# A change to a kernel

A Trainium2 kernel in Tile for eight cores. Each change is traced through the code before it is run; then its result is given, and at the end why.

## The inputs

From the reference program:

~~~python
kernel_name = 'mk_xattn_ffn_d1_seqx_r2_e29240'
~~~

The reference program's inputs, by name, type and shape, before any split over the cores:

~~~text
x: bfloat16 [16, 224, 512]
ctx_1024: bfloat16 [16, 750, 512]
L0_xattn_Wq: bfloat16 [512, 512]
L0_xattn_bq: bfloat16 [512]
L0_xattn_Wk: bfloat16 [512, 512]
L0_xattn_bk: bfloat16 [512]
L0_xattn_Wv: bfloat16 [512, 512]
L0_xattn_bv: bfloat16 [512]
L0_xattn_Wo: bfloat16 [512, 512]
L0_xattn_bo: bfloat16 [512]
L0_ffn_w_gate: bfloat16 [1408, 512]
L0_ffn_w_up: bfloat16 [1408, 512]
L0_ffn_w_down: bfloat16 [512, 1408]
~~~

## The kernel

This version passes the check below. Parts that the changes do not touch are left out, as marked.

~~~python
import math
from contextlib import ExitStack
from concourse import bass, mybir
from concourse.masks import make_identity
from concourse.kernels.custom_comms.mesh import tile_mesh_allgather_device
BF = mybir.dt.bfloat16
F32 = mybir.dt.float32
I16 = mybir.dt.int16
I32 = mybir.dt.int32
A = mybir.AluOpType
AF = mybir.ActivationFunctionType
AX = mybir.AxisListType
NB, SQ, SK, D = 2, 224, 750, 512
TP = 112
KP = 125
NKT = 6
# ... lines 17 to 24 stand in the diff
def input_shard_spec():
    all8 = ("core_a", "core_b", "hbm")
    quad = ("core_a", "core_b")
# ... lines 28 to 33 stand in the diff
    }
def bcast(ap, n):
    return ap.unsqueeze(2).broadcast_to([ap.shape[0], ap.shape[1], n])
def kernel(tc, ins, outs):
    nc = tc.nc
    out = outs[0]
    PS = bass.MemoryType.PSUM
    with ExitStack() as stack:
        open_pool = lambda **k: stack.enter_context(tc.tile_pool(**k))
        cp = open_pool(name="const", bufs=1)
        wp = open_pool(name="work", bufs=2)
        psS = open_pool(name="pS", bufs=2, space=PS)
        psA = open_pool(name="pA", bufs=1, space=PS)
        psG = open_pool(name="pG", bufs=3, space=PS)
        early = ExitStack()
        ep = early.enter_context(tc.tile_pool(name="early", bufs=1))
        wnat = {}
        ctx = [ep.tile([KP, NKT, D], BF, name=f"ctx{b}") for b in range(NB)]
        xs = [cp.tile([TP, 2, D], BF, name=f"xin{b}") for b in range(NB)]
        cview = [ins["ctx_1024"][b].rearrange("(t p) d -> p t d", p=KP) for b in range(NB)]
        xview = [ins["x"][b].rearrange("(t p) d -> p t d", p=TP) for b in range(NB)]
        def load_w(name, eng, half):
            if name not in wnat:
                wnat[name] = ep.tile([128, 4, D], BF, name=f"nat_{name}")
# ... lines 58 to 64 stand in the diff
        load_b(0, "bq", nc.scalar)
        load_b(1, "bk", nc.scalar)
        nc.sync.dma_start(out=ctx[0][:, 0:2, :], in_=cview[0][:, 0:2, :])
        nc.sync.dma_start(out=ctx[0][:, 2:4, :], in_=cview[0][:, 2:4, :])
        load_w("Wk", nc.scalar, 0)
        nc.sync.dma_start(out=ctx[0][:, 4:6, :], in_=cview[0][:, 4:6, :])
        load_w("Wq", nc.sync, 0)
        load_w("Wv", nc.sync, 0)
        load_w("Wv", nc.sync, 1)
        W = ep.tile([128, I + IH], BF, name="Wffn")
        wg, wu, wd = ins["L0_ffn_w_gate"], ins["L0_ffn_w_up"], ins["L0_ffn_w_down"]
        Wgu = W[:, 0:I].rearrange("p (t c) -> p t c", c=128)
        nc.sync.dma_start(out=Wgu[:, 0:5, :], in_=wg[0:640, :].rearrange("(t p) c -> p t c", p=128))
        nc.sync.dma_start(out=Wgu[0:64, 5, :], in_=wg[640:704, :])
        nc.sync.dma_start(out=Wgu[64:128, 5, :], in_=wu[0:64, :])
        load_w("Wk", nc.sync, 1)
        load_w("Wq", nc.sync, 1)
        nc.sync.dma_start(out=Wgu[:, 6:11, :], in_=wu[64:704, :].rearrange("(t p) c -> p t c", p=128))
# ... lines 83 to 100 stand in the diff
        nc.vector.memset(mhalf[:], -0.5)
        tasks = []
        def T(eng, fn, *deps, acq=(), rel=(), at=0, mode="full", lag=0):
            t = dict(eng=eng, fn=fn, deps=list(deps), acq=acq, rel=rel, at=at, mode=mode, lag=lag, id=len(tasks), users=[])
            for d in t["deps"]:
                d["users"].append(t)
            tasks.append(t)
            return t
        def order(slots):
            for t in reversed(tasks):
                t["rank"] = min(t["eng"].values()) + t["lag"] + max((u["rank"] + 150 for u in t["users"]), default=0)
            free = dict(slots)
            clock = {e: 0.0 for e in ("PE", "ACT", "DVE", "Pool", "SP")}
            mode = "full"
            left, done, out_, rels = list(tasks), {}, [], []
            while left:
                best = None
                for t in left:
                    if any(d["id"] not in done for d in t["deps"]):
                        continue
                    for e, ns in t["eng"].items():
                        ready = t["at"]
                        for d in t["deps"]:
                            end, de = done[d["id"]]
                            ready = max(ready, end + d["lag"] + (180 if de != e else (0 if e == "PE" else 127)))
                        start = max(ready, max(clock.values()) if e == "ALL" else clock[e])
                        if e == "ALL":
# ... lines 128 to 144 left out
                        key = (when, -t["rank"], t["id"])
# ... lines 146 to 150 left out
                _, t, e, fin, when = best
# ... lines 152 to 165 left out
                else:
                    clock[e] = fin
                    if e == "PE":
                        mode = t["mode"]
# ... lines 170 to 174 left out
        ENG = {"DVE": nc.vector, "ACT": nc.scalar, "Pool": nc.gpsimd}
        def evac(e, o, i):
            (nc.vector.tensor_copy if e == "DVE" else nc.scalar.copy)(o, i)
# ... lines 178 to 184 left out
        def ev32(n):
            return {"DVE": 70 + 1.04 * n, "ACT": act_ns(n)}
        def ev16(n):
            return {"DVE": 60 + 0.53 * n, "ACT": act_ns(n)}
        def mm(cols):
            return {"PE": cols / 1.95}
        R = {}
        WT, ctxTt, WTt = {}, {}, {}
        def transpose_w(name, o, at):
            if name not in WT:
                WT[name] = cp.tile([128, 4, D], BF, name=f"T_{name}")
            key = ("w", name, o)
            def pe(e):
                R[key] = ps = psG.tile([128, 4, 2, 128], BF, name="g")
                for o2 in range(2):
                    for c in range(4):
                        nc.tensor.transpose(ps[:, c, o2, :], wnat[name][:, o + o2, c * 128:(c + 1) * 128], ident[:])
            p = T(mm(8 * 128), pe, acq=("G",), at=at)
            q = T(ev16(1024), lambda e: evac(e, WT[name][:, :, o * 128:(o + 2) * 128], R.pop(key)[:].rearrange("p c o k -> p c (o k)")), p, rel=("G",))
            WTt[name, o] = WTt[name, o + 1] = q
        ctxT = cp.tile([128, 4, NB * SK], BF, name="ctxT")
        def transpose_ctx(b, t, at):
            key = ("c", b, t)
            def pe(e):
                R[key] = ps = psG.tile([128, 4, 2, 128], BF, name="g")
                for t2 in range(2):
                    for c in range(4):
                        nc.tensor.transpose(ps[:, c, t2, :KP], ctx[b][:, t + t2, c * 128:(c + 1) * 128], ident[:KP, :KP])
            def ev(e):
                evac(e, ctxT[:, :, b * SK + t * KP: b * SK + (t + 2) * KP].rearrange("p c (t k) -> p c t k", k=KP), R.pop(key)[:, :, :, :KP])
            p = T(mm(8 * 125), pe, acq=("G",), at=at)
            ctxTt[b, t] = T(ev16(1000), ev, p, rel=("G",))
        def layernorm(src, dst, cost, *deps, at=0):
            k = len(tasks)
            st = wp.tile([TP, 6], F32, name=f"ln_st{k}", bufs=1)
            mv = wp.tile([TP, 2], F32, name=f"ln_mv{k}", bufs=1)
            rs = wp.tile([TP, 1], F32, name=f"ln_rs{k}", bufs=1)
            def stats(e):
                nc.vector.bn_aggr(mv[:], st[:])
                nc.vector.tensor_scalar(rs[:], mv[:, 1:2], 1e-5, None, A.add)
            a = T({"DVE": 602}, lambda e: nc.vector.bn_stats(st[:], src()), *deps, at=at)
            b = T({"DVE": 272}, stats, a)
            c = T({"Pool": 505}, lambda e: nc.gpsimd.tensor_tensor(rs[:], rs[:], mhalf[:TP, :1], A.pow), b)
            return T({"DVE": cost}, lambda e: nc.vector.tensor_scalar(dst(), src(), mv[:, 0:1], rs[:], A.subtract, A.mult), c)
# ... lines 229 to 235 stand in the diff
            xnT[b] = wp.tile([128, 4, 2 * TP], BF, name=f"xnT{b}", bufs=1)
            ln = [layernorm(lambda t=t: xs[b][:, t, :], lambda t=t: xn[:, t, :], 210, at=at) for t in range(2)]
            def pe(e):
                R["x", b] = ps = psG.tile([128, 4, 2, TP], BF, name="g")
                for t in range(2):
                    for c in range(4):
                        nc.tensor.transpose(ps[:, c, t, :], xn[:, t, c * 128:(c + 1) * 128], ident[:TP, :TP])
            p = T(mm(8 * TP), pe, *ln, acq=("G",))
            xnTt[b] = T(ev16(896), lambda e: evac(e, xnT[b][:], R.pop(("x", b))[:].rearrange("p c t k -> p c (t k)")), p, rel=("G",))
        def proj_q(b, o):
            def pe(e):
                R["q", b, o] = pq = psG.tile([128, SQ], F32, name="g")
                for c in range(4):
                    nc.tensor.matmul(pq[:], WT["Wq"][:, c, o * 128:(o + 1) * 128], xnT[b][:, c, :], start=(c == 0), stop=(c == 3))
            p = T(mm(4 * SQ), pe, WTt["Wq", o], xnTt[b], bias_p, acq=("G",))
            Qt[b, o] = T({"DVE": 358, "ACT": act_ns(SQ)}, lambda e: biased(e, QT[:, o, b * SQ:(b + 1) * SQ], R.pop(("q", b, o))[:], biasT[:, o:o + 1]), p, bias_t, rel=("G",))
        def proj_k(b, o):
            Kt[b, o] = []
            for n in range(2):
                s = b * SK + n * 375
                def pe(e, s=s):
                    R["k", o, s] = pk = psG.tile([128, 375], F32, name="g")
                    for c in range(4):
                        nc.tensor.matmul(pk[:], WT["Wk"][:, c, o * 128:(o + 1) * 128], ctxT[:, c, s:s + 375], start=(c == 0), stop=(c == 3))
                p = T(mm(1500), pe, WTt["Wk", o], ctxTt[b, 2 * n], ctxTt[b, 2 * n + 2], bias_p, acq=("G",))
                Kt[b, o].append(T(
# ... lines 262 to 265 left out
            def pe(e):
                R["v", i] = pv = psG.tile([KP, D], F32, name="g")
                for c in range(4):
                    nc.tensor.matmul(pv[:], ctxT[:, c, i * KP:(i + 1) * KP], WT["Wv"][:, c, :], start=(c == 0), stop=(c == 3))
# ... lines 270 to 272 left out
        every = cp.tile([128, 8, SLOT], BF, name="every")
        w_am = ep.tile([128, nblk], F32, name="w_am")
        w_sc = ep.tile([128, nblk], F32, name="w_sc")
        w_rs = ep.tile([128, nblk], F32, name="w_rs")
        Wfq = ep.tile([128, I + IH], BF, name="W_q")
        Wb = W[:, :].rearrange("p (b k) -> p b k", k=16)
        def quant_weights(j, at):
            n3 = 44
            sl = slice(j * n3, (j + 1) * n3)
            am, sc, rs = w_am[:, sl], w_sc[:, sl], w_rs[:, sl]
            key = ("wq", j)
            def scales(e):
                nc.vector.tensor_scalar(sc, am, 1.0 / 6.0, 1e-12, A.mult, A.max)
                nc.vector.reciprocal(rs, sc)
                nc.vector.tensor_scalar(rs, rs, 1.0 - 2.0 ** -20, None, A.mult)
            def scaled(e):
                R[key] = (ep.tile([128, n3, 16], F32, name="w_v", bufs=2), ep.tile([128, n3, 16], F32, name="w_e", bufs=2))
                nc.vector.tensor_tensor(R[key][0][:], Wb[:, sl, :], bcast(rs, 16), A.mult)
            def rounded(e):
                v, g = R[key]
                nc.gpsimd.tensor_tensor(v[:], v[:], g[:], A.add)
                nc.gpsimd.tensor_tensor(v[:], v[:], g[:], A.subtract)
                nc.gpsimd.tensor_tensor(Wfq[:, j * 704:(j + 1) * 704].rearrange("p (b k) -> p b k", k=16), v[:], bcast(sc, 16), A.mult)
            a = T({"DVE": 802}, lambda e: nc.vector.tensor_reduce(am, Wb[:, sl, :], AX.X, A.max, apply_absolute_value=True), at=at)
            a = T({"DVE": 782}, scales, a)
            a = T({"DVE": 802}, scaled, a, acq=("W",))
            a = T({"DVE": 435}, lambda e: nc.vector.tensor_scalar(R[key][1][:].bitcast(I32), R[key][0][:].bitcast(I32), 0x7F800000, None, A.bitwise_and), a)
            a = T({"DVE": 435}, lambda e: nc.vector.tensor_scalar(R[key][1][:], R[key][1][:], 1.0, 1.5 * 2.0 ** 22, A.max, A.mult), a)
# ... lines 301 to 323 stand in the diff
                key = ("P", b, o, kp)
                def scores(e, prs, kp=kp, key=key):
                    R.setdefault(key, {})
                    for pr in prs:
                        R[key][pr] = psS.tile([128, 2, D], F32, name="s")
                    for kk in range(2):
                        kt = b * NKT + 2 * kp + kk
                        for pr in prs:
                            for h in (2 * pr, 2 * pr + 1):
                                nc.tensor.matmul(
                                    R[key][pr][:KP, h % 2, kk * SQ:(kk + 1) * SQ],
                                    KT[32 * h:32 * h + 32, o, kt * KP:(kt + 1) * KP],
                                    QT[32 * h:32 * h + 32, o, b * SQ:(b + 1) * SQ],
                                    start=True, stop=True,
                                )
                def exp(e, pr, key=key):
                    p = wp.tile([KP, 2, 2, SQ], BF, name="P", bufs=PBUFS)
# ... lines 341 to 353 stand in the diff
                if kps[0] == 0:
                    R["av", b, o] = psA.tile([128, 2, SQ], F32, name="av")
                acc = R["av", b, o]
                for kp in kps:
# ... lines 358 to 376 stand in the diff
                evac(e, avs[:], R.pop(("av", b, o))[:])
            def recip(e):
# ... lines 379 to 392 stand in the diff
            gsum = wp.tile([128, 1], F32, name="gsum", bufs=1)
            nc.vector.tensor_scalar(good[:], chk[:, 4 * b:4 * b + 4], SAFE, None, A.is_lt)
            nc.vector.tensor_reduce(gsum[:], good[:], AX.X, A.add)
            R["gsum", b] = gsum
        def sum_good(b):
            R["pf", b] = pf = psG.tile([1, 1], F32, name="g")
            nc.tensor.matmul(pf[:], R["gsum", b][:], ones_f[:], start=True, stop=True)
        def guard(b, sp):
            ok = nc.values_load(
                flags[b][0:1, 0:1], min_val=0, max_val=512,
                skip_runtime_bounds_check_because="the flag is a count of 512 comparisons and only steers a branch",
            )
            with tc.If(ok < 512):
                safe_attention(b, sp)
        def safe_attention(b, sp):
            u = psG.tile([128, D], F32, name="g")
# ... lines 409 to 414 stand in the diff
                nc.vector.tensor_copy(
                    qst[:], QT[:, bass.ds(o, 1), bass.ds(b * SQ + t * TP, TP)].rearrange("p a c -> p (a c)")
                )
                nc.vector.tensor_copy(vst[:], V[:, b * NKT:(b + 1) * NKT, bass.ds(o * 128, 128)])
                for h in range(4):
                    r = slice(32 * h, 32 * h + 32)
                    sc = sp.tile([TP, SK], F32, name="sc", bufs=1)
                    for n in range(2):
                        kst = sp.tile([128, 375], BF, name="kst", bufs=1)
                        ks = slice(b * SK + n * 375, b * SK + (n + 1) * 375)
                        nc.vector.tensor_copy(kst[:], KT[:, bass.ds(o, 1), ks].rearrange("p a c -> p (a c)"))
                        nc.tensor.matmul(s, qst[r, :], kst[r, :], start=True, stop=True)
                        nc.vector.tensor_copy(sc[:, n * 375:(n + 1) * 375], s)
                    mx = sp.tile([TP, 1], F32, name="mx", bufs=1)
                    nc.vector.tensor_reduce(mx[:], sc[:], AX.X, A.max)
                    nc.vector.tensor_scalar(mx[:], mx[:], -sscale, None, A.mult)
                    p = sp.tile([TP, SK], BF, name="p", bufs=1)
                    sm = sp.tile([TP, 1], F32, name="sm", bufs=1)
                    nc.scalar.activation(p[:], sc[:], AF.Exp, bias=mx[:], scale=sscale, accum_out=sm[:])
                    nc.vector.reciprocal(sm[:], sm[:])
                    nc.vector.tensor_scalar(p[:], p[:], sm[:], None, A.mult)
                    for k in range(NKT):
                        nc.tensor.transpose(pt[:, k, :TP], p[:, k * KP:(k + 1) * KP], ident[:TP, :TP])
                    pT = sp.tile([KP, NKT, TP], BF, name="pT", bufs=1)
# ... lines 439 to 451 stand in the diff
                if "ffn" not in pools:
                    early.close()
# ... lines 454 to 477 stand in the diff
            v3 = lambda t: t.rearrange("p (b k) -> p b k", k=16)
            ratio = n / 704.0
            def absmax(e):
                fp = pools["ffn"]
                R[key] = [fp.tile([TP, nb], F32, name=f"q_{x}", bufs=QBUFS) for x in ("am", "sc", "rs")]
                R[key] += [fp.tile([TP, n], BF, name=f"q_{x}", bufs=QBUFS) for x in ("v", "e")]
                nc.vector.tensor_reduce(R[key][0][:], v3(src()), AX.X, A.max, apply_absolute_value=True)
            a = T({"DVE": 70 + 735 * ratio}, absmax, *deps, acq=("Q",))
            a = T({"DVE": 90}, lambda e: nc.vector.tensor_scalar(R[key][1][:], R[key][0][:], 1.0 / 6.0, 1e-12, A.mult, A.max), a)
            a = T({"DVE": 344 * ratio + 20}, lambda e: nc.vector.reciprocal(R[key][2][:], R[key][1][:]), a)
            a = T({"Pool": 1400 * ratio} if "v" in pool else {"DVE": 70 + 735 * ratio}, lambda e: ENG[e].tensor_tensor(
                v3(R[key][3][:]), v3(src()), bcast(R[key][2][:], 16), A.mult), a, rel=free)
            a = T({"DVE": 60 + 190 * ratio}, lambda e: nc.vector.tensor_scalar(
                R[key][4][:].bitcast(I16), R[key][3][:].bitcast(I16), 0x7F80, None, A.bitwise_and), a)
            a = T({"DVE": 60 + 190 * ratio}, lambda e: nc.vector.tensor_scalar(R[key][4][:], R[key][4][:], 1.0, 96.0, A.max, A.mult), a)
            a = T({"DVE": 65 + 370 * ratio}, lambda e: nc.vector.tensor_tensor(R[key][3][:], R[key][3][:], R[key][4][:], A.add), a)
            a = T({"DVE": 65 + 370 * ratio}, lambda e: nc.vector.tensor_tensor(R[key][3][:], R[key][3][:], R[key][4][:], A.subtract), a)
            def last(e):
# ... lines 496 to 514 stand in the diff
            p = T(mm(4 * TP), tr, q, acq=("G",))
            xqTt[g] = T(ev16(448), lambda e: evac(e, xqT[:, :, g * TP:(g + 1) * TP], R.pop(("xq", g))[:]), p, rel=("G",))
        sent = []
        def piece(g, i, hh, lo, hi, shared, after, final):
            k, w = (g, i), hi - lo
            ns = 2 if w > D else 1
            sw = w // ns
            def proj(e, base, act, name):
                R["ps", k, base] = pg = psS.tile([TP, 2, D], F32, name="s")
                for c in range(4):
                    for sub in range(ns):
                        s = base + lo + sub * sw
                        nc.tensor.matmul(
                            pg[:, sub, 0:sw], xqT[:, c, g * TP:(g + 1) * TP], every[:, 2 * c + hh, s:s + sw],
                            start=(c == 0), stop=(c == 3),
                        )
            def act(e, base, func, name):
                R[name, k] = t = pools["ffn"].tile([TP, IH], BF, name=name, bufs=UBUFS)
                nc.scalar.activation(
                    t[:, 0:w].rearrange("p (s c) -> p s c", s=ns), R.pop(("ps", k, base))[:, 0:ns, 0:sw], func)
            def hmul(e):
                R["h", k] = h = pools["ffn"].tile([TP, IH], BF, name="h", bufs=2)
                nc.vector.tensor_tensor(h[:, 0:w], R.pop(("up", k))[:, 0:w], R.pop(("sg", k))[:, 0:w], A.mult)
# ... lines 538 to 557 stand in the diff
                done.append(T({"ACT": act_ns(w)}, lambda e, a=(base, func, name): act(e, *a), p, rel=("S",), acq=(name,)))
# ... lines 559 to 570 stand in the diff
                ths.append(piece(g, k, hh, lo, hi, shared, after, k == len(pieces) - 1))
                if k:
                    ths[k]["deps"].append(ths[0])
                    ths[0]["users"].append(ths[k])
            parts = 1 if g < 3 else 2
            n = D // parts
            def down(e, k, i):
# ... lines 578 to 590 stand in the diff
                if e == "Pool":
                    nc.gpsimd.tensor_tensor(og[:], R.pop(("pe", g))[:], x1[:, g, :], A.add)
                else:
                    nc.vector.tensor_tensor(og[:], R.pop(("pd", g, i))[:], x1[:, g, cols], A.add)
            def drain(e):
                R["pe", g] = t = pools["ffn"].tile([TP, n], F32, name="pe", bufs=1)
                nc.scalar.copy(t[:], R.pop(("pd", g, 0))[:])
            land = (ctxT, KT, V, ctxT)[g][:TP].rearrange("p a c -> p (a c)")[:, :8 * D]
            def gather(e, i):
                R["ga", g, i] = ga = land[:, i * 8 * n:(i + 1) * 8 * n].rearrange("p (r f) -> p r f", r=8)
                tile_mesh_allgather_device(tc, ga, R.pop(("og", g, i))[:], "R p f -> S p R f", replica_groups=GROUPS)
            def store(e, i):
                b, t = divmod(g, 2)
                ov = out[:, :, i * n:(i + 1) * n].rearrange("(r b) (t p) d -> b t p r d", b=2, p=TP)
                nc.sync.dma_start(out=ov[b, t], in_=R.pop(("ga", g, i)))
            before = []
            for i in range(parts):
# ... lines 608 to 614 stand in the diff
                    r = T({"ACT": act_ns(n)}, drain, d, rel=(slot,))
                    r = T({"Pool": 1200}, lambda e, i=i: resid(e, i), r)
                else:
                    r = T({"DVE": 70 + 1.04 * n}, lambda e, i=i: resid(e, i), d, rel=(slot,))
# ... lines 619 to 625 stand in the diff
        def warm(e, i):
            if i == 0:
                R["warm"] = psA.tile([128, 256], F32, name="av")
            nc.tensor.matmul(R["warm"][:], zeros[:, 0:128], zeros[:], start=True, stop=True)
        prev = ()
        for i in range(NWARM):
# ... lines 632 to 639 stand in the diff
        for t, at in zip((0, 2, 4), (3300, 4800, 6400)):
            transpose_ctx(0, t, at)
        transpose_w("Wk", 0, 5600)
        transpose_w("Wq", 0, 7200)
        transpose_w("Wv", 0, 8000)
        transpose_w("Wv", 2, 8800)
        transpose_w("Wk", 2, 10700)
        transpose_w("Wq", 2, 11500)
        wq = [quant_weights(j, at) for j, at in enumerate((9900, 12400, 12900))]
# ... lines 649 to 651 left out
        for t in range(NKT):
            proj_v(0, t)
        for o in range(4):
            attention(0, o)
        norm_x(1, X_AT[1])
        for t in (0, 2, 4):
            transpose_ctx(1, t, 15200)
        for o in range(4):
            proj_k(1, o)
            proj_q(1, o)
        for t in range(NKT):
# ... lines 663 to 680 stand in the diff
~~~

## The check

Each version is built for the chip and then run in the instruction-level simulator with its race detector on. The run must end, and the outputs must be finite and agree with the reference within bounds. A version can fail by a data race, a semaphore race, a deadlock, NaN or inf, wrong values, a read of memory that it has not written, or a refusal by the build. The simulator fills memory that was never written with NaN and refuses most reads of bytes that still belong to an earlier tile. Tile gives a tile its slot at its first write; tiles of one tag take their slots in the order in which the code first writes them, while other ready work may be reordered; a deadlock over slots is found when the kernel is built.

## Change 1, to the kernel above

~~~diff
--- before.py
+++ after.py
@@ -17,8 +17,9 @@
 I = 1408
 IH = 704
 GROUPS = [list(range(8))]
-SLOT = I + 6 * 128
-AVG = (((0, 1, 2),), ((0, 1), (2,)))
+WO = I + 6 * 128
+SLOT = WO + 4 * 64
+AVG = (((0, 1), (2,)), ((0, 1), (2,)))
 SPLIT = 14
 NWARM = 18
 SAFE = 2.0 ** 60
@@ -28,6 +29,7 @@
     return {
         "x": (all8, None, None),
         "ctx_1024": (all8, None, None),
+        "L0_xattn_Wo": (all8, None),
         "L0_ffn_w_gate": ("hbm", quad),
         "L0_ffn_w_up": ("hbm", quad),
         "L0_ffn_w_down": (quad, "hbm"),
@@ -58,7 +60,7 @@
             o = slice(2 * half, 2 * half + 2)
             src = ins[f"L0_xattn_{name}"][:, :].rearrange("(o p) c -> p o c", p=128)
             eng.dma_start(out=wnat[name][:, o, :], in_=src[:, o, :])
-        bias_nat = cp.tile([16, 128], BF, name="bias_nat")
+        bias_nat = cp.tile([12, 128], BF, name="bias_nat")
         def load_b(i, n, eng):
             eng.dma_start(out=bias_nat[4 * i:4 * i + 4, :], in_=ins[f"L0_xattn_{n}"].rearrange("(o p) -> o p", p=128))
         nc.scalar.dma_start(out=xs[0][:], in_=xview[0])
@@ -83,18 +85,16 @@
         nc.sync.dma_start(out=W[:, I:I + IH], in_=wd[:, :])
         nc.sync.dma_start(out=ctx[1][:], in_=cview[1])
         nc.sync.dma_start(out=xs[1][:], in_=xview[1])
-        load_w("Wo", nc.sync, 0)
-        load_w("Wo", nc.sync, 1)
+        wo_nat = ep.tile([64, D], BF, name="wo_nat")
+        nc.sync.dma_start(out=wo_nat[:], in_=ins["L0_xattn_Wo"][:, :])
         ident = cp.tile([128, 128], BF, name="ident")
         make_identity(nc, ident[:])
         load_b(2, "bv", nc.gpsimd)
-        load_b(3, "bo", nc.gpsimd)
-        bo_row = cp.tile([1, D], BF, name="bo_row")
-        nc.gpsimd.dma_start(out=bo_row[:], in_=ins["L0_xattn_bo"].rearrange("(o p) -> o p", o=1))
+        bo_rep = cp.tile([TP, D], BF, name="bo_rep")
+        nc.gpsimd.dma_start(
+            out=bo_rep[:], in_=ins["L0_xattn_bo"].rearrange("(a o) -> a o", a=1).broadcast_to([TP, D]))
         ones = cp.tile([128, 32], BF, name="ones")
         nc.vector.memset(ones[:], 1.0)
-        ones_row = cp.tile([1, 128], BF, name="ones_row")
-        nc.vector.memset(ones_row[:], 1.0)
         ones_f = cp.tile([128, 1], F32, name="ones_f")
         nc.vector.memset(ones_f[:], 1.0)
         mhalf = cp.tile([128, 2], F32, name="mhalf")
@@ -229,7 +229,7 @@
         QT = cp.tile([128, 4, NB * SQ], BF, name="QT")
         KT = cp.tile([128, 4, NB * SK], BF, name="KT")
         V = cp.tile([KP, NB * NKT, D], BF, name="V")
-        biasT = cp.tile([128, 16], F32, name="biasT")
+        biasT = cp.tile([128, 12], F32, name="biasT")
         xnT, xnTt, Kt, Qt, Vt = {}, {}, {}, {}, {}
         def norm_x(b, at):
             xn = wp.tile([TP, 2, D], BF, name=f"xn{b}", bufs=1)
@@ -301,23 +301,38 @@
             return T({"Pool": 4770}, rounded, a, rel=("W",))
         def share_weights(wq):
             send = ep.tile([128, SLOT], BF, name="send")
-            nc.gpsimd.memset(send[:, I + 5 * 128:], 0.0)
             evs = []
-            for t0, n, deps in ((0, 8, wq[:2]), (8, 8, wq[1:]), (16, 1, wq[2:])):
-                w = 128 if n == 8 else 64
-                def pe(e, t0=t0, n=n, w=w):
-                    R["s", t0] = ps = psG.tile([w, n, 128], BF, name="g")
-                    for t in range(n):
-                        nc.tensor.transpose(ps[:, t, :], Wfq[:, (t0 + t) * 128:(t0 + t) * 128 + w], ident[:])
-                p = T(mm(n * 128), pe, *deps, acq=("G",))
-                evs.append(T(ev16(n * 128), lambda e, t0=t0, n=n, w=w: evac(
-                    e, send[0:w, t0 * 128:(t0 + n) * 128], R.pop(("s", t0))[:].rearrange("p t k -> p (t k)")), p, rel=("G",)))
-            return T({"Pool": 300}, lambda e: tile_mesh_allgather_device(
-                tc, every[:], send[:], "R p f -> S p R f", replica_groups=GROUPS), *evs, lag=18000)
+            for t0, deps in ((0, wq[:2]), (8, wq[1:])):
+                def pe(e, t0=t0):
+                    R["s", t0] = ps = psG.tile([128, 8, 128], BF, name="g")
+                    for t in range(8):
+                        nc.tensor.transpose(ps[:, t, :], Wfq[:, (t0 + t) * 128:(t0 + t + 1) * 128], ident[:])
+                p = T(mm(8 * 128), pe, *deps, acq=("G",))
+                evs.append(T(ev16(8 * 128), lambda e, t0=t0: evac(
+                    e, send[:, t0 * 128:(t0 + 8) * 128], R.pop(("s", t0))[:].rearrange("p t k -> p (t k)")), p, rel=("G",)))
+            def tail(e):
+                R["s", "t"] = ps = psG.tile([128, 4, 128], BF, name="g")
+                nc.tensor.transpose(ps[:, 0, :], Wfq[:, 1984:2112], ident[:])
+                nc.tensor.transpose(ps[0:64, 1, :], Wfq[:, 2048:2112], ident[:])
+                for c in range(4):
+                    nc.tensor.transpose(ps[:, 2 + c // 2, c % 2 * 64:c % 2 * 64 + 64], wo_nat[:, c * 128:(c + 1) * 128], ident[:64, :64])
+            def tail_out(e):
+                ps = R.pop(("s", "t"))
+                evac(e, send[64:128, 2048:2176], ps[64:128, 0, :])
+                evac(e, send[0:64, 2048:2176], ps[0:64, 1, :])
+                evac(e, send[:, WO:SLOT], ps[:, 2:4, :].rearrange("p t k -> p (t k)"))
+            p = T(mm(512), tail, wq[2], acq=("G",), at=17500)
+            evs.append(T({"DVE": 450, "ACT": 600}, tail_out, p, rel=("G",)))
+            t = T({"Pool": 300}, lambda e: tile_mesh_allgather_device(
+                tc, every[:], send[:], "R p f -> S p R f", replica_groups=GROUPS), *evs, lag=20000)
+            def join(e):
+                blk = every[64:128, :, I + 640:I + 768].rearrange("p (c two) k -> p c two k", two=2)
+                ENG[e].tensor_copy(blk[:, :, 0, :], blk[:, :, 1, :])
+            return t, T({"Pool": 600, "DVE": 200}, join, t)
         OT = cp.tile([128, 4, NB * SQ], BF, name="OT")
         chk = cp.tile([128, 8], F32, name="chk")
         sscale = 1.0 / math.sqrt(32.0)
-        OTt, exps, last_s, avs_t = {}, [], [], []
+        OTt, check_t, exps, last_s, avs_t = {}, {}, [], [], []
         def attention(b, o):
             done = []
             for kp in range(3):
@@ -341,13 +356,19 @@
                     nc.scalar.activation(
                         p[:].rearrange("p j k q -> p j (k q)"), R[key][pr][:KP, :, 0:2 * SQ], AF.Exp, scale=sscale
                     )
-                    R[key][pr] = p
+                    R[key][pr] = [p, None]
+                def pair(e, pr, key=key):
+                    p = R[key][pr]
+                    p[1] = wp.tile([KP, 2, SQ], BF, name="PP", bufs=PPBUFS)
+                    ENG[e].tensor_tensor(p[1][:], p[0][:, :, 0, :], p[0][:, :, 1, :], A.add)
                 ready = [*Kt[b, o], Qt[b, o], *avs_t[-2:-1]]
                 ex = []
                 for prs in ((0, 1),) if 3 * len(avs_t) + kp < SPLIT else ((0,), (1,)):
                     s = T(mm(448), lambda e, prs=prs, f=scores: f(e, prs), *ready, *last_s, acq=("S",) * len(prs), mode="row")
                     last_s[:] = [s]
-                    ex += [T({"ACT": 798}, lambda e, pr=pr, f=exp: f(e, pr), s, rel=("S",), acq=("P",)) for pr in prs]
+                    for pr in prs:
+                        x = T({"ACT": 798}, lambda e, pr=pr, f=exp: f(e, pr), s, rel=("S",), acq=("P",))
+                        ex.append(T({"Pool": 980, "DVE": 310}, lambda e, pr=pr, f=pair: f(e, pr), x, acq=("PP",)))
                 exps.extend(ex)
                 done += ex
             def av(e, kps):
@@ -358,19 +379,22 @@
                     P = R.pop(("P", b, o, kp))
                     for kk in range(2):
                         kt = 2 * kp + kk
-                        for which in range(2):
-                            for h in range(4):
-                                col = (o * 4 + h) * 32
-                                lhsT = V[:, b * NKT + kt, col:col + 32] if which == 0 else ones[:KP, :]
-                                nc.tensor.matmul(
-                                    acc[32 * h:32 * h + 32, which, :], lhsT, P[h // 2][:, h % 2, kk, :],
-                                    start=(kt == 0 and which == 0), stop=(kt == NKT - 1), skip_group_check=True,
-                                )
+                        for h in range(4):
+                            col = (o * 4 + h) * 32
+                            nc.tensor.matmul(
+                                acc[32 * h:32 * h + 32, 0, :], V[:, b * NKT + kt, col:col + 32], P[h // 2][0][:, h % 2, kk, :],
+                                start=(kt == 0), stop=(kt == NKT - 1), skip_group_check=True,
+                            )
+                    for h in range(4):
+                        nc.tensor.matmul(
+                            acc[32 * h:32 * h + 32, 1, :], ones[:KP, :], P[h // 2][1][:, h % 2, :],
+                            start=False, stop=(kp == 2), skip_group_check=True,
+                        )
             prev = None
             for kps in AVG[-1] if (b, o) == (1, 3) else AVG[0]:
                 deps = done[2 * kps[0]:2 * kps[-1] + 2] + [Vt[b, t] for t in range(2 * kps[0], 2 * kps[-1] + 2)] + ([prev] if prev else [])
-                prev = T(mm(896 * len(kps)), lambda e, kps=kps: av(e, kps), *deps,
-                         acq=("A",) * (kps[0] == 0), rel=("P", "P") * len(kps), mode="col")
+                prev = T(mm(672 * len(kps)), lambda e, kps=kps: av(e, kps), *deps,
+                         acq=("A",) * (kps[0] == 0), rel=("P", "P", "PP", "PP") * len(kps), mode="col")
             avs_t.append(prev)
             def save(e):
                 R["avs", b, o] = avs = wp.tile([128, 2, SQ], F32, name="avs", bufs=2)
@@ -379,14 +403,23 @@
                 R["rec", b, o] = rec = wp.tile([128, SQ], F32, name="rec", bufs=1)
                 nc.vector.reciprocal(rec[:], R["avs", b, o][:, 1, :])
             def scale(e):
+                ENG[e].tensor_tensor(OT[:, o, b * SQ:(b + 1) * SQ], R["avs", b, o][:, 0, :], R["rec", b, o][:], A.mult)
+            def check(e):
                 avs, rec = R.pop(("avs", b, o)), R.pop(("rec", b, o))
-                nc.vector.tensor_tensor(OT[:, o, b * SQ:(b + 1) * SQ], avs[:, 0, :], rec[:], A.mult)
                 nc.vector.tensor_tensor_reduce(
                     avs[:, 0, :], avs[:, 1, :], rec[:], 1.0, 0.0, A.add, A.max, chk[:, 4 * b + o:4 * b + o + 1]
                 )
+            def bias(e):
+                dst = OT[:, o, b * SQ:(b + 1) * SQ]
+                if e == "ACT":
+                    nc.scalar.activation(dst, dst, AF.Identity, bias=biasT[:, 8 + o:9 + o])
+                else:
+                    ENG[e].tensor_scalar(dst, dst, biasT[:, 8 + o:9 + o], None, A.add)
             c = T(ev32(448), save, prev, rel=("A",), acq=("N",))
             d = T({"DVE": 1470}, recip, c)
-            OTt[b, o] = T({"DVE": 620}, scale, d, rel=("N",))
+            m = T({"DVE": 300, "Pool": 560}, scale, d)
+            check_t[b, o] = T({"DVE": 310}, check, m, rel=("N",))
+            OTt[b, o] = T({"Pool": 350, "DVE": 130, "ACT": 250}, bias, m)
         flags = [cp.tile([1, 1], I32, name=f"flag{b}") for b in range(NB)]
         def count_good(b):
             good = wp.tile([128, 4], F32, name="good", bufs=1)
@@ -409,6 +442,8 @@
             s, po = u[:TP, 0:375], u[:, 0:TP]
             pt = u[:KP, :].bitcast(BF).rearrange("p (k c) -> p k c", c=128)
             with tc.For_i(0, 4, 1) as o, tc.For_i(0, 2, 1) as t:
+                bst = sp.tile([128, 1], F32, name="bst", bufs=1)
+                nc.vector.tensor_copy(bst[:], biasT[:, bass.ds(8 + o, 1)])
                 qst = sp.tile([128, TP], BF, name="qst", bufs=1)
                 vst = sp.tile([KP, NKT, 128], BF, name="vst", bufs=1)
                 ost = sp.tile([128, TP], BF, name="ost", bufs=1)
@@ -439,13 +474,13 @@
                     nc.vector.tensor_copy(pT[:], pt[:, :NKT, :TP])
                     for k in range(NKT):
                         nc.tensor.matmul(po[r, :], vst[:, k, r], pT[:, k, :], start=(k == 0), stop=(k == NKT - 1))
-                    nc.vector.tensor_copy(ost[r, :], po[r, :])
+                    nc.vector.tensor_scalar(ost[r, :], po[r, :], bst[r, :], None, A.add)
                 nc.vector.tensor_copy(
                     OT[:, bass.ds(o, 1), bass.ds(b * SQ + t * TP, TP)].rearrange("p a c -> p (a c)"), ost[:]
                 )
         pools = {}
         def checkpoint(b, *before):
-            a = T({"DVE": 280}, lambda e: count_good(b), *[OTt[b, o] for o in range(4)])
+            a = T({"DVE": 280}, lambda e: count_good(b), *[check_t[b, o] for o in range(4)])
             p = T({"PE": 30}, lambda e: sum_good(b), a, acq=("G",))
             f = T({"DVE": 65}, lambda e: nc.vector.tensor_copy(flags[b][:], R.pop(("pf", b))[:]), p, rel=("G",))
             def emit(e):
@@ -454,24 +489,14 @@
                     pools["ffn"] = open_pool(name="ffn", bufs=2, reuse_waits="tile")
                 guard(b, pools["ffn"])
             f["lag"] = 700
-            return T({"ALL": 1000}, emit, f, *before, acq=("G",), rel=("G",))
-        cvec = cp.tile([TP, D], F32, name="cvec")
+            return T({"ALL": 1000}, emit, f, *[OTt[b, o] for o in range(4)], *before, acq=("G",), rel=("G",))
         x1 = cp.tile([TP, 4, D], F32, name="x1")
         xqT = cp.tile([128, 4, 4 * TP], BF, name="xqT")
         xbt, xqTt = {}, {}
-        def bias_const():
-            bvr = ep.tile([128, 4, TP], BF, name="bvr")
-            def pe(e):
-                R["pc"] = pc = psG.tile([TP, D], F32, name="g")
-                for c in range(4):
-                    nc.tensor.matmul(pc[:], bvr[:, c, :], WT["Wo"][:, c, :], start=(c == 0), stop=False)
-                nc.tensor.matmul(pc[:], ones_row[:, :TP], bo_row[:], start=False, stop=True)
-            a = T({"Pool": 500}, lambda e: nc.gpsimd.tensor_copy(bvr[:], bcast(biasT[:, 8:12], TP)), bias_t)
-            p = T(mm(2560), pe, a, WTt["Wo", 0], WTt["Wo", 2], acq=("G",))
-            c = T(ev32(512), lambda e: evac(e, cvec[:], R.pop("pc")[:]), p, rel=("G",))
+        def x_bias():
             for g in range(4):
                 xbt[g] = T({"Pool": 1200}, lambda e, g=g: nc.gpsimd.tensor_tensor(
-                    x1[:, g, :], xs[g // 2][:, g % 2, :], cvec[:], A.add), c, at=X_AT[g // 2])
+                    x1[:, g, :], xs[g // 2][:, g % 2, :], bo_rep[:], A.add), at=X_AT[g // 2])
         def quant(src, dst, nb, *deps, free=(), pre=None, pool="q"):
             n = nb * 16
             key = ("Q", len(tasks))
@@ -496,19 +521,21 @@
                 q = R.pop(key)
                 ENG[e].tensor_tensor(v3(dst()), v3(q[3][:]), bcast(q[1][:], 16), A.mult)
             return T({"Pool": 1330 * ratio} if "q" in pool else {"DVE": 70 + 735 * ratio}, last, a, rel=("Q",), **(pre or {}))
-        def wo_ln(g, ok):
+        def wo_ln(g, ok, shared):
             b = g // 2
             xn2 = wp.tile([TP, D], BF, name=f"xn2_{g}", bufs=1)
             xq = wp.tile([TP, D], BF, name=f"xq_{g}", bufs=1)
             def pe(e):
                 R["wo", g] = po = psG.tile([TP, D], F32, name="g")
                 for c in range(4):
-                    nc.tensor.matmul(po[:], OT[:, c, g * TP:(g + 1) * TP], WT["Wo"][:, c, :], start=(c == 0), stop=(c == 3))
+                    nc.tensor.matmul(
+                        po[:], OT[:, c, g * TP:(g + 1) * TP], every[:, :, WO + c * 64:WO + (c + 1) * 64],
+                        start=(c == 0), stop=(c == 3))
             def tr(e):
                 R["xq", g] = ps = psG.tile([128, 4, TP], BF, name="g")
                 for c in range(4):
                     nc.tensor.transpose(ps[:, c, :], xq[:, c * 128:(c + 1) * 128], ident[:TP, :TP])
-            p = T(mm(2048), pe, ok, *[OTt[b, o] for o in range(4)], WTt["Wo", 0], WTt["Wo", 2], acq=("G",))
+            p = T(mm(2048), pe, ok, shared, *[OTt[b, o] for o in range(4)], acq=("G",))
             a = T({"DVE": 602}, lambda e: nc.vector.tensor_tensor(x1[:, g, :], R.pop(("wo", g))[:], x1[:, g, :], A.add), p, xbt[g], rel=("G",))
             n = layernorm(lambda: x1[:, g, :], lambda: xn2[:], 340, a)
             q = quant(lambda: xn2[:], lambda: xq[:], 32, n)
@@ -538,20 +565,25 @@
             def hq():
                 R["hq", k] = t = pools["ffn"].tile([TP, IH], BF, name="hq", bufs=3)
                 return t[:, 0:w]
-            chunks = [(j, min(128, hi - j * 128)) for j in range(lo // 128, (hi + 127) // 128)]
-            full = sum(n == 128 for _, n in chunks)
+            first, full, tail = lo // 128, (hi - lo) // 128, hi == IH
+            if full * 128 + lo > 640:
+                full -= 1
             def tr(e):
                 R["th", k] = ps = psG.tile([128, 6, TP], BF, name="g")
                 t = R.pop(("hq", k))
-                for j, n in chunks:
-                    nc.tensor.transpose(ps[:n, j - lo // 128, :], t[:, j * 128 - lo:j * 128 - lo + n], ident[:TP, :TP])
+                for j in range(full):
+                    nc.tensor.transpose(ps[:, j, :], t[:, j * 128:(j + 1) * 128], ident[:TP, :TP])
+                if tail:
+                    m = 64 if hh == 0 else 128
+                    nc.tensor.transpose(ps[0:m, full, :], t[:, w - m:w], ident[:TP, :TP])
             def ev(e):
                 if ("hqT", g) not in R:
                     R["hqT", g] = pools["ffn"].tile([128, 2, 6, TP], BF, name="hqT", bufs=HBUFS)
-                ps, t, j0 = R.pop(("th", k)), R["hqT", g], lo // 128
-                evac(e, t[:, hh, j0:j0 + full, :], ps[:, 0:full, :])
-                if full < len(chunks):
-                    evac(e, t[0:64, hh, j0 + full, :], ps[0:64, full, :])
+                ps, t = R.pop(("th", k)), R["hqT", g]
+                evac(e, t[:, hh, first:first + full, :], ps[:, 0:full, :])
+                if tail:
+                    r = slice(64 * hh, 64 * hh + 64)
+                    evac(e, t[r, 0, 5, :], ps[r, full, :])
             done = []
             for base, func, name in ((0, AF.Silu, "sg"), (IH, AF.Identity, "up")):
                 p = T(mm(4 * w), lambda e, a=(base, func, name): proj(e, *a), xqTt[g], shared, *after, acq=("S",))
@@ -559,12 +591,12 @@
             m = T({"DVE": 65 + 0.526 * w}, hmul, *done, acq=("h",), rel=("sg", "up"))
             pool = ("vq", "vq", "vq", "q")[g] if not final or g < 3 else ""
             q = quant(lambda: R["h", k][:, 0:w], hq, w // 16, m, free=("h",), pool=pool, pre=dict(acq=("hq",)))
-            p = T(mm(len(chunks) * TP), tr, q, acq=("G",), rel=("hq",))
+            p = T(mm((full + tail) * TP), tr, q, acq=("G",), rel=("hq",))
             cost = {"ACT": act_ns(full * TP) + 150} if g < 3 else {"ACT": act_ns(full * TP) + 150, "DVE": 60 + 0.53 * full * TP + 120}
             t = T(cost, ev, p, acq=("H",) * (i == 0), rel=("G",))
-            t["chunks"] = (hh, chunks)
+            t["chunks"] = [(hh, j) for j in range(first, first + full)] + [(0, 5)] * (tail and hh)
             return t
-        def ffn(g, shared, after):
+        def ffn(g, shared, joined, after):
             ths = []
             pieces = ((0, 0, IH), (1, 0, IH)) if g < 3 else ((0, 0, IH), (1, 0, 384), (1, 384, IH))
             for k, (hh, lo, hi) in enumerate(pieces):
@@ -578,13 +610,12 @@
                 if k == 0:
                     R["pd", g, i] = psA.tile([TP, n], F32, name="av") if i == 0 else psG.tile([TP, n], F32, name="g")
                 pd = R["pd", g, i]
-                hh, chunks = ths[k]["chunks"]
-                for j, w in chunks:
-                    rhs = every[:w, :, I + j * 128:I + (j + 1) * 128].rearrange("p (c two) k -> p c two k", two=2)
+                for hh, j in ths[k]["chunks"]:
+                    rhs = every[:, :, I + j * 128:I + (j + 1) * 128].rearrange("p (c two) k -> p c two k", two=2)
                     rhs = rhs[:, 4 * i // parts:4 * (i + 1) // parts, hh, :]
                     nc.tensor.matmul(
-                        pd[:], R["hqT", g][:w, hh, j, :], rhs, start=(k == 0 and j == 0),
-                        stop=(k == len(ths) - 1 and j == chunks[-1][0]))
+                        pd[:], R["hqT", g][:, hh, j, :], rhs, start=(k == 0 and j == 0),
+                        stop=(k == len(ths) - 1 and (hh, j) == ths[k]["chunks"][-1]))
             def resid(e, i):
                 R["og", g, i] = og = pools["ffn"].tile([TP, n], BF, name="og")
                 cols = slice(i * n, (i + 1) * n)
@@ -608,7 +639,7 @@
                 slot = ("A", "G")[i]
                 for k, th in enumerate(ths):
                     last = k == len(ths) - 1
-                    d = T(mm(len(th["chunks"][1]) * n), lambda e, k=k, i=i: down(e, k, i), th, *before,
+                    d = T(mm(len(th["chunks"]) * n), lambda e, k=k, i=i: down(e, k, i), th, joined, *before,
                           acq=(slot,) * (k == 0), rel=("H",) * (last and i == parts - 1))
                     before = [d]
                 if g < 2:
@@ -619,7 +650,7 @@
                 t = T({"Pool": 400}, lambda e, i=i: gather(e, i), r, *sent, lag=1000 + 4000 // parts)
                 sent[:] = [t]
                 T({"SP": 600}, lambda e, i=i: store(e, i), t, lag=4000)
-        PBUFS, QBUFS, UBUFS, HBUFS = 11, 5, 2, 3
+        PBUFS, PPBUFS, QBUFS, UBUFS, HBUFS = 9, 6, 5, 2, 3
         X_AT = (4000, 16000)
         zeros = ep.tile([128, 256], BF, name="zeros")
         nc.vector.memset(zeros[:], 0.0)
@@ -632,8 +663,8 @@
             prev = (T({"PE": 213}, lambda e, i=i: warm(e, i), *prev, at=700, acq=("A",) * (i == 0), rel=("A",) * (i == NWARM - 1)),)
         prev[0]["lag"] = 1e6
         def load_bias(e):
-            R["pb"] = pb = psG.tile([128, 16], BF, name="g")
-            nc.tensor.transpose(pb[:], bias_nat[:], ident[:16, :16])
+            R["pb"] = pb = psG.tile([128, 12], BF, name="g")
+            nc.tensor.transpose(pb[:], bias_nat[:], ident[:12, :12])
         bias_p = T({"PE": 30}, load_bias, acq=("G",), at=6400)
         bias_t = T({"DVE": 81}, lambda e: nc.vector.tensor_copy(biasT[:], R.pop("pb")[:]), bias_p, rel=("G",))
         norm_x(0, X_AT[0])
@@ -663,18 +694,16 @@
             proj_v(1, t)
         for o in range(4):
             attention(1, o)
-        transpose_w("Wo", 0, 16800)
-        transpose_w("Wo", 2, 17600)
-        bias_const()
-        shared = share_weights(wq)
-        ok0 = checkpoint(0, shared, WTt["Wo", 0], WTt["Wo", 2], ctxTt[1, 0], ctxTt[1, 2], ctxTt[1, 4])
+        x_bias()
+        shared, joined = share_weights(wq)
+        ok0 = checkpoint(0, shared, ctxTt[1, 0], ctxTt[1, 2], ctxTt[1, 4])
         ok1 = checkpoint(1)
         for g in range(4):
-            wo_ln(g, (ok0, ok1)[g // 2])
+            wo_ln(g, (ok0, ok1)[g // 2], shared)
         for g in range(4):
-            ffn(g, shared, last_s)
+            ffn(g, shared, joined, last_s)
         stack.enter_context(tc.manual_schedule())
-        slots = dict(G=3, S=2, A=1, P=PBUFS, N=2, W=2, Q=QBUFS, h=2, hq=3, sg=UBUFS, up=UBUFS, H=HBUFS)
+        slots = dict(G=3, S=2, A=1, P=PBUFS, PP=PPBUFS, N=2, W=2, Q=QBUFS, h=2, hq=3, sg=UBUFS, up=UBUFS, H=HBUFS)
         plan = order(slots)
         for _, _, t, e in plan:
             t["fn"](e)
~~~

### Trace

1. Hunks in order.
 - Constants: `WO = 2176`, `SLOT = 2432`; `AVG[0]` is split into `(0,1)` and `(2,)`.
 - Input spec: `L0_xattn_Wo` is sharded eight ways on rows.
 - `bias_nat` goes to 12 rows; `wo_nat [64, 512]` and `bo_rep [112, 512]` replace full Wo, `bo_row` and `ones_row`.
 - `biasT` goes to 12 columns.
 - `share_weights`: a packed tail block, Wo in the slot, and a `join` copy on `every`.
 - Attention: `pair` sums with tag `PP`, fewer denominator matmuls, and `scale` split into `scale`, `check` and `bias`.
 - Safe path: `bst` and a biased `ost`. Checkpoint deps change.
 - `bias_const` gives way to `x_bias`; `wo_ln` reads `every`.
 - FFN: the two 64-row tails share block `(0,5)`.
 - `PBUFS` 11 to 9, `PPBUFS` 6, driver calls.

2. Wo layout. The old operand came from `transpose_w`, so WT[p, c, o] = Wo[o, 128c+p]; rows are output features. 512/8 = 64 rows per core, matching `wo_nat`. `tail` transposes `wo_nat[:, c*128:(c+1)*128]`, 64 by 128, with `ident[:64,:64]` into 128 by 64 at block `2 + c//2`, half `c%2`. For c=0 this is columns 0..63 of block 2; for c=3, columns 64..127 of block 3. Flattened, the columns are c*64, so `send[:, WO:SLOT]` has 256 columns in c order. The read `every[:, :, WO + c*64:WO + (c+1)*64]` is [128, 8, 64], 512 outputs in rank order. Is rank order shard order? The axes are (core_a, core_b, hbm), and the FFN code indexes ranks as `2 * c + hh` with c the quad index, so the orders agree.

3. Is all of `send` written now that the memset is gone? Loops t0=0 and 8 write 0..1023 and 1024..2047. `tail_out` writes 2048..2175 on partitions 64..127 and 0..63, and then 2176..2431. Every byte is covered. In PSUM, block 1 above partition 63 is unwritten, but only `ps[0:64, 1, :]` is read. The tile is 128 by 4 by 128 bf16, 1 KiB, inside one bank. The Trainium skill's PSUM page says a 2-byte transpose writes pairs and clears only bits, not data; all runs are even and 4-byte aligned, so earlier blocks survive.

4. Deps of those transposes. Columns 0..1023 need quant parts 0 and 1 (704 each); 1024..2047 need parts 1 and 2; 1984..2111 need part 2. `wq[:2]`, `wq[1:]` and `wq[2]` cover them.

5. Tail data. `Wfq[:, 1984:2112]` transposed puts columns 2048..2111 on partitions 64..127; the second transpose puts the same columns on 0..63. So each rank's tail stands on both halves. `join` takes `every[64:128, :, 2048:2176]`, splits ranks as (c two), and copies two=1 onto two=0. Rank 2c then has hh=0's tail below and hh=1's above. Source and destination ranks differ, so there is no overlap. The operands are SBUF bf16 on Pool or DVE, with no PSUM operand. `down` depends on `joined`, so the emission order is right, and Tile sees the accesses.

6. FFN pieces by hand. (0,0,704): first 0, full 5, m=64, columns 640..703 to partitions 0..63, stored at `t[0:64, 0, 5, :]`. (1,0,704): m=128, columns 576..703, of which partitions 64..127 are 640..703, stored at `t[64:128, 0, 5, :]`. (1,0,384): full 3, no tail. (1,384,704): w=320, full 2, 256+384=640 is not above 640, tail from local 192..319, again global 576..703. Chunk lists: hh=0 gives five entries, since `tail and hh` is 0; the last hh=1 piece adds `(0,5)`.

7. Could `(0,5)` be read half written? Piece 0 writes the lower half before `down` k=0, since that depends on `th`, and later k values follow through `before`. The final piece's own `th` writes the upper half. The start flag falls on k=0, j=0, which is hh=0; stop is on the last chunk `(0,5)`. Both rhs halves come from step 5. Sound.

8. Accumulation of `av`. The bank holds 2*224*4 = 1792 bytes. At kt=0 each head's numerator matmul starts its own 32-partition quadrant, clearing bits there. Then kt=1, then the denominators with `start=False`: bits at columns 224..447 are clear in all four quadrants, so they overwrite. kp=1 and 2 add, and no further start occurs. By the page's first idiom (disjoint columns, one `first_mm` per quadrant) this is right. The sum of PP over kp equals the sum over kt; the bf16 rounding of each pair is a small relative error.

9. Names in `pair`. `exp` stores `[p, None]`; `pair` fills index 1; `av` reads `[0]` and `[1]`. `done` now holds the pair tasks, still two per kp in both the joint and split cases, so `done[2*kps[0]:2*kps[-1]+2]` gives 0..3 and 4..5. Slots: one head takes six PP; the first `av` frees four P and four PP, the second two of each. P has 9 buffers, one head needs 6. A later head could block an earlier one only if its pairs took PP first; its exps follow through the `last_s` chain, so its pairs become ready later.

10. `rec` has `bufs=1`, while N allows two heads. Could `recip` of the next head be emitted before `check` of the present one? Its first write would then wait for a read that stands later on DVE: a deadlock. The window was one DVE task after `recip`; now it is `scale` (300 or 560 ns) plus `check` (310 ns). Heads are paced by six exps of 798 ns, about 4.8 µs apart on ACT, so `check` is normally emitted first. By rank, `recip` of the next head stands above `check`, so a DVE backlog of several µs would be needed. Most of the selection lines 128 to 174 are left out. The possibility stays open but is not shown.

11. Bias semantics. Attention weights sum to one, so adding bv after normalisation replaces the Wo·bv term in `cvec`. OT partition p of block o is feature 128o+p; `biasT[:, 8+o]` holds bv there. bo enters through `bo_rep`, a row DMA with a repeating source. `biasT` is written before OT exists, since Qt depends on `bias_t`. `bias` on ACT, Pool or DVE touches SBUF only. `check` overwrites `avs[:, 0, :]` after `scale` through dep m.

12. Checkpoint. The flag waits for `check_t`; `emit` waits for every biased OT, so the branch overwrites finished OT. In the branch, `bst[r, :]` and `po[r, :]` share start partition 32h, with one PSUM tensor input. `early.close()` happens after `shared` and ctx 1 transposes; `wo_nat` is consumed before `shared` and `send` by it. `join` uses only `every`, in the const pool.

13. Space. `every` grows 4096 B; PP adds 5376 and P drops 3584; `bo_rep` adds 1024. Gone are WT Wo 4096, `cvec` 2048, `bo_row` 1024 and `ones_row` 256. The net is below zero (−512), and early loses nearly 4 KiB. No pressure.

14. Weighing. Layouts, chunk indices, flags and first writes all close. The riskiest new access is the 128-row read of `hqT[:, 0, 5, :]` against joined `every`, closed by the `joined` dep and the `before` chain. The one residual is the single `rec` buffer of step 10, which depends on the plan. The forecast is a pass.

Verdict before the run: it passes the check (chance of passing: 75 in 100).

### Result

The version deadlocked.

~~~text
concourse.bass_interp.DeadlockException: Deadlock detected!
Tile rec_1508 (needed by I-1509, InstReciprocal from kernel.py::404) is waiting for a slot of tag 'rec' (without tag= or offset=, a tile's tag is its name) of pool 'work' (bufs=1); all of that tag's slots are held by rec_1392.
If the tiles on a line above must be live at the same time, raise bufs= for their tag or give some of them another tag.
Core 0, ins I-1527, InstTensorTensor from kernel.py::363 deadlocked waiting for instruction I-1509, InstReciprocal from kernel.py::404 to start in instruction I-1527
Core 0, ins I-1528, InstTensorTensor from kernel.py::406 deadlocked waiting for instruction I-1509, InstReciprocal from kernel.py::404 to complete in instruction I-1528
Core 0, ins I-1529, InstReciprocal from kernel.py::512 deadlocked waiting for instruction I-1527, InstTensorTensor from kernel.py::363 to start in instruction I-1529
Core 0, ins I-1553, InstMatmult from kernel.py::389 deadlocked waiting for instruction I-1527, InstTensorTensor from kernel.py::363 to complete in instruction I-1553
Core 0, ins I-1554, InstMatmult from kernel.py::389 deadlocked waiting for instruction I-1527, InstTensorTensor from kernel.py::363 to complete in instruction I-1554
Core 0, ins I-1554, InstMatmult from kernel.py::389 deadlocked waiting for instruction I-1553, InstMatmult from kernel.py::389 to start in instruction I-1554
Core 0, ins I-1557, InstBNStats from kernel.py::225 deadlocked waiting for instruction I-1529, InstReciprocal from kernel.py::512 to start in instruction I-1557
Core 0, ins I-1558, InstTensorScalarPtr from kernel.py::417 deadlocked waiting for instruction I-1528, InstTensorTensor from kernel.py::406 to complete in instruction I-1558
Core 0, ins I-1560, InstTensorTensor from kernel.py::363 deadlocked waiting for instruction I-1527, InstTensorTensor from kernel.py::363 to start in instruction I-1560
Core 0, ins I-1560, InstTensorTensor from kernel.py::363
~~~

## Trying a fix

Step 10 already found it: `rec` has `bufs=1`. `rec_1508`, needed by the reciprocal I-1509, waits for `rec_1392`, whose last reader `check` stands later on DVE than the next head's `recip`. `N` admits two heads until `check`, so two `rec` slots match it.

~~~diff
--- before.py
+++ after.py
@@ -401,5 +401,5 @@
                 evac(e, avs[:], R.pop(("av", b, o))[:])
             def recip(e):
-                R["rec", b, o] = rec = wp.tile([128, SQ], F32, name="rec", bufs=1)
+                R["rec", b, o] = rec = wp.tile([128, SQ], F32, name="rec", bufs=2)
                 nc.vector.reciprocal(rec[:], R["avs", b, o][:, 1, :])
             def scale(e):
~~~

`save` takes `N` before `recip` and `check` gives it back, so at most two `rec` tiles are live and a third first write follows a finished emission of `check`. The second slot costs 896 bytes, turning the net of -512 into +384 for const and work. A recount of the printed tiles leaves some KiB free in both the early and the ffn phase. A later fault that the deadlock hid remains the main risk. Chance of passing: 86 in 100.

The patched version passed the check.

The run confirms that two `rec` slots remove the deadlock and that no second fault shows in the check; the patched version was not run on a chip. The patch cures the fault and adds no order. It gives up 896 bytes per partition and no part of the change. The message names only the holder. The printed code gives the reader: `check` is the last task to read `rec`, it depends on `scale` and it runs only on DVE, so the held slot means that it was emitted after the next `recip`. The printed code shows no other place that needs mending.

## Why change 1 failed

By the message, a tile's first write waits while every slot of its tag is held; a slot returns only after its tile's last use. Under `manual_schedule`, once every slot is held, and the last read of the old tile whose slot is to be reused is on the same engine as the next first write, the emitted order must therefore put that read before that write; a planner counter no larger than `bufs` that spans allocation to that last read assures this. Before the change, `N=2` stood beside one `rec` as well. Both reads then sat in the one DVE task that depends on `recip`, and the emitted order put it before the next `recip`.

On a chip. The build stops while the instructions are being ordered, so no program exists and nothing reaches a chip.

The trace in hindsight. Step 10 named the exact cycle and then discounted it: "Heads are paced by six exps of 798 ns, about 4.8 µs apart on ACT, so `check` is normally emitted first." That assumes that saves follow the exps evenly and that neither DVE nor Pool has a backlog. The printed code does not assure this. `av` depends on PE and on pair sums. `scale` may be placed on Pool at 560 ns beside pair sums of 980 ns. DVE may also take pair sums of 310 ns, besides its `quant` and layernorm tasks.

The step itself noted that the next `recip` outranks `check`. Setting `N=2` against one `rec` shows that no printed counter or dependency forbids the order. Whether the plan takes it rests partly on lines left out, but the longer window was visible. Step 14 then let the unresolved point yield a pass.

In step 13 the net −512 is right, but the early pool's saving is 4096 + 896 − 1024 − 512 = 3456 bytes before padding, so "nearly 4 KiB" was loose.

To carry over. When a task holding a tile's last read is split under a planned order, compare the tile's `bufs` with the planner counter that spans allocation to that last read. If the counter admits more holders than `bufs`, look for a dependency that forces the old read before the new write, and do not rely on typical timing.
